# A change to a kernel

A Trainium2 kernel in raw Bass. Each change is traced through the code before it is run; then its result is given, and at the end why.

## The inputs

From the reference program:

~~~python
kernel_name = 'mk_decoder_preln_d1_seqx_r8_9339b6'
~~~

The reference program's inputs, by name, type and shape:

~~~text
x: float32 [16, 256, 128]
ctx_768: float32 [16, 1601, 96]
L0_attn_w_q: float32 [128, 128]
L0_attn_b_q: float32 [128]
L0_attn_w_k: float32 [128, 128]
L0_attn_b_k: float32 [128]
L0_attn_w_v: float32 [128, 128]
L0_attn_b_v: float32 [128]
L0_attn_w_out: float32 [128, 128]
L0_attn_b_out: float32 [128]
L0_xattn_Wq: float32 [128, 1024]
L0_xattn_Wk: float32 [96, 1024]
L0_xattn_Wv: float32 [96, 1024]
L0_xattn_Wo: float32 [1024, 128]
L0_xattn_bo: float32 [128]
L0_ffn_attention_mask: float32 [4, 1, 512, 512]
L0_ffn_position_ids: int32 [4, 512]
L0_ffn_router_w: float32 [128, 1]
L0_ffn_router_b: float32 [1]
L0_ffn_wq: float32 [128, 128]
L0_ffn_wk: float32 [128, 128]
L0_ffn_wv: float32 [128, 128]
L0_ffn_wo: float32 [128, 128]
L0_ffn_w1: float32 [128, 512]
L0_ffn_w2: float32 [512, 128]
L0_ffn_ln1: float32 [128]
L0_ffn_ln2: float32 [128]
~~~

## The kernel

This version passes the check below. Parts that the changes do not touch are left out, as marked.

~~~python
from collections import namedtuple
from contextlib import ExitStack
import numpy as np
import concourse.bass as bass
from concourse import mybir
F32 = mybir.dt.float32
BF16 = mybir.dt.bfloat16
F16 = mybir.dt.float16
I32 = mybir.dt.int32
ALU = mybir.AluOpType
ACT = mybir.ActivationFunctionType
AX_X = mybir.AxisListType.X
AX_XY = mybir.AxisListType.XY
P = 128
B, S, D = 16, 256, 128
T = S // P
NC, DC = 1601, 96
H, DH = 16, 64
KT = 13
KP = -(-NC // KT)
KFULL = NC - (KP - 1) * KT
EVEN_ROWS = KP // 16 * 16
HP = H // 2
QD = 4
MC = H * DC // P
QC = MC // QD
W2 = 2 * S
TILES = HP * KT
TOTAL = B * TILES
LAST_PAIRS = TOTAL // 2 - 4
F = 512
FH, FD = 16, 8
CAP = S // 8
NSEL = CAP - 1
MB, MS = 4, 512
NG = B // 4
LN_EPS, RMS_EPS = 1e-5, 1e-6
ROPE_BASE = 10000.0
PRING = 10
ERING = 12
AV_LAG = 8
ROUND_LAG = 2
LO_LAG = 4
NQ = 4
NKEY = KT * KP // NQ
EARLY = 4
SA_SCALE = float(D) ** -0.5
TURN = (6.28125, 0.00193500518798828125, 3.0199159819560e-07)
MAGIC = 1.5 * 2.0 ** 23
REST = 2.0 ** -6
KEEP = 1.0 - REST
SHIFT = 6
EXPONENT = 0x7F800000
SHIFT_ROW = 4096.0
LEAST = -3.0e38
UNREAD = 32
PI = 3.1415925
Step = namedtuple("Step", "kind a i")
def self_attention(b):
    return [(k, b) for k in ("ln_stats0", "ln0", "sa_t", "sa_qk", "sa_v", "sa_s", "sa_turn", "sa_o",
                             "ln_stats1", "sa_n2", "sa_f")]
def chosen(gq):
    kinds = ((1, "c_gather"), (0, "c_rs1"), (0, "c_ra1"), (1, "c_turn"), (1, "c_qkm"), (0, "c_rope"), (1, "c_val"),
             (1, "c_tqk"), (0, "c_keys"), (1, "c_sc"), (1, "c_texp"), (0, "c_den"), (1, "c_att"), (1, "c_tatt"),
             (1, "c_po"), (0, "c_rs2"), (0, "c_ra2"), (1, "c_thid"), (1, "c_up"), (1, "c_down"))
    return [(u, (k, gq)) for u, k in kinds] + [(1, ("c_scat", gq, b4)) for b4 in range(4)]
SA_PLACES = (5, 8, 10, 12, 30, 32, 56)
SEL_PLACE = 35
TURN_PLACES = (55, 60, 62, 64)
SIGMA_PLACE = 68
CHOSEN_PLACES = (82, 83, 84, 87, 94)
LATER = {
    "act": {"c_gather": 1, "c_sc": 5, "c_tatt": 1, "c_texp": -1, "c_turn": -1, "sa_f": 1, "sa_qk": 1,
            "sa_turn": 1},
    "dve": {"c_att": -2, "c_ra2": -1, "c_rope": 2, "c_rs1": 1, "c_scat": 1, "c_thid": 2, "keys": 1,
            "ln_stats1": -2, "norm": 1, "proj": 1, "sel_rank": 1},
    "pool": {"c_rs1": 1, "c_rs2": -2, "c_turn": 4, "ln_stats0": 3, "ln_stats2": -1, "norm": 3},
}
Q_LEAD, MAX_LEAD, ROW_LEAD = 38, 35, 9
FIRST_HEADS = ((2, 4, 0, 6, 8), (4, 8, 7, 19, 20), (8, 12, 20, 40, 43), (12, 16, 43, 66, 69))
def beside_plan():
    at = {}
    for gq in range(NG - 1):
        places = iter([TILES * b + k for b in range(4 * gq + 4, 4 * gq + 8) for k in CHOSEN_PLACES])
        n = 0
        for uses_bank, step in chosen(gq):
            n = next(p for p in places if p > n) if uses_bank else n + 1
            at.setdefault(n // TILES, []).append((n % TILES, step))
    return at
def transposes_of(b):
    return [("ctx_t", b, part, t0, min(t0 + 7, KT)) for part in range(2) for t0 in (0, 7)]
def context_of(b):
    return [(k, b, x) for k in ("ctx_hi", "ctx_lo") for x in range(2)]
def spread(steps, first, last):
    return [(first + k * (last - first + 1) // len(steps), step) for k, step in enumerate(steps)]
def maximum(n, ht):
    return [("diff", n, ht), ("base", n, ht), ("fold", n, ht)]
def ahead(n):
    if n == 0:
        todo = [(max(KT * hp - Q_LEAD, 5 * hp - 5), ("q", n, hp)) for hp in range(2, HP)]
        groups = FIRST_HEADS
    else:
        todo = [(KT * hp - Q_LEAD, ("q", n, hp)) for hp in range(HP)]
        firsts = [(h, KT * h // 2) for h in range(0, H, EARLY)]
        groups = [(h, h + EARLY, k - MAX_LEAD, k - ROW_LEAD - 3, k - ROW_LEAD) for h, k in firsts]
    for h0, h1, start, end, row in groups:
# ... lines 107 to 110 left out
def plan(b, beside):
    n = b + 1
    todo = [(k, step) for k, step in ahead(b) if k >= 0]
    if b >= 1:
        after = AV_LAG + KT + 5
# ... lines 116 to 119 left out
        todo += [(9, ("ln_stats0", 1)), (12, ("ln0", 1))]
        todo += [(10 + 4 * x, ("load_x", x)) for x in range(2, B)] + [(72, ("load_rest",))]
        todo += [(10, ("ctx_max", 1)), (18, ("sigma", 1)), (22, ("ctx_scale", 1))]
    if b + 2 < B:
        todo += [(SIGMA_PLACE - 10, ("ctx_max", b + 2)), (SIGMA_PLACE, ("sigma", b + 2)),
                 (SIGMA_PLACE + 2, ("ctx_scale", b + 2))]
        todo += [(96, ("ln_stats0", b + 2)), (101, ("ln0", b + 2))]
# ... lines 127 to 137 left out
    stats, norm, turn, qk, val, sc, probs, att, stats1, norm1, x2 = self_attention(0)
# ... lines 139 to 157 left out
def whole_order(engine):
    shift = LATER.get(engine, {})
    out, stream = [], []
    def put(n, kind, *a):
        stream.append((n + shift.get(kind, 0), len(stream), (kind, *a)))
    out += opening(engine)
    groups, todo = beside_plan(), []
    for n in range(TOTAL + AV_LAG):
        b, k = n // TILES, n % TILES
        if k == 0 and b < B:
            todo = plan(b, groups)
        if k == AV_LAG + (29 if b == 0 else 12) and b + 2 < B:
            put(n, "load_ctx", b + 2)
        if n < TOTAL:
            put(n, "st", n)
        late = n - AV_LAG
        if late >= 1 and late % KT == 1:
            put(n, "av", late - 1)
        if late >= 0 and late % KT:
            put(n, "av", late)
        if n % 2 and ROUND_LAG <= n < TOTAL + ROUND_LAG:
            put(n, "round", n // 2 - ROUND_LAG // 2)
        if n % 2 and LO_LAG <= n < TOTAL + LO_LAG:
            put(n, "lo", n // 2 - LO_LAG // 2)
        while todo and todo[0][0] <= k and b < B:
            put(n, *todo.pop(0)[1])
        done = n - AV_LAG - (KT - 1)
        if done >= 2 and (done - 2) % KT == 0:
            put(n, "norm", (done - 2) // KT)
        for late, step in ((-1, ("turn_u", 0)), (1, ("turn_u", 1)), (5, ("proj",))):
            late += KT
            if done >= late and (done - late) % (2 * KT) == KT:
                quad = (done - late) // (2 * KT)
                put(n, step[0], quad // QD, quad % QD, *step[1:])
    out += [step for _, _, step in sorted(stream)]
    out += [("norm", B * HP - 1), ("turn_u", B - 1, QD - 1, 0), ("turn_u", B - 1, QD - 1, 1), ("proj", B - 1, QD - 1)]
    out += [("ln_stats2", B - 1), ("sel_w", B - 1), ("sel_row", B - 1)]
    out += [("sel_count", B - 1, 0), ("sel_count", B - 1, 1), ("sel_rank", B - 1)]
    out += [step for _, step in chosen(NG - 1)]
    seen, steps = {}, []
    for kind, *a in out:
        seen[kind] = seen.get(kind, 0) + 1
        steps.append(Step(kind, tuple(a), seen[kind]))
    return steps
SPARE = {
    "sa_t": "sa_xT", "sa_qk": "sa_k", "sa_v": "sa_vp", "sa_s": "sa_ex", "sa_turn": "sa_exT", "sa_o": "sa_x1",
    "sa_f": "x2_lo", "wvo": "crow", "ctx_t": "ct", "q": "q_lo", "placemax": "pm_hi", "turn_u": "ut", "proj": "pj_x",
    "sigma": "sg_max", "gtop": "gt_max",
    "sel_row": "sel_cnt", "c_gather": "cg_mr", "c_turn": "c_mrT", "c_qkm": "c_qk", "c_val": "c_vx", "c_tqk": "c_fqk",
    "c_sc": "c_sc0", "c_texp": "c_eT", "c_att": "c_on", "c_tatt": "c_oT", "c_po": "c_xa", "c_thid": "c_gs",
    "c_up": "c_ht", "c_down": "c_x2", "c_scat": "c_out",
}
class Waits:
    def __init__(self, eng):
        self.eng, self.seen = eng, {}
    def wait_ge(self, sem, value):
        if self.seen.get(id(sem), 0) < value:
            self.eng.wait_ge(sem, value)
            self.seen[id(sem)] = value
def build(nc, a, out):
    with ExitStack() as ctx:
        def sb(name, shape, dt=F32, until=ctx):
            return until.enter_context(nc.sbuf_tensor(name, shape, dt))
        sems = {}
        def sg(name):
            if name not in sems:
                sems[name] = ctx.enter_context(nc.semaphore(name))
            return sems[name]
        pe, act, dve, pool, sp = nc.tensor, nc.scalar, nc.vector, nc.gpsimd, nc.sync
        PS = ctx.enter_context(nc.psum_tensor("PS", [P, 8, 512], F32))
# ... lines 228 to 233 left out
        headmask = sb("headmask", [P, FH])
# ... lines 235 to 242 left out
        fwq = sb("fwq", [P, 2, P])
        fwv = sb("fwv", [P, P])
        fwo = sb("fwo", [P, P])
        fw1 = sb("fw1", [P, F])
        fw2 = sb("fw2", [P, F // P, P])
        ln1r = sb("ln1r", [P, P])
        ln2r = sb("ln2r", [P, P])
        rwr = sb("rwr", [P, P])
        rbc = sb("rbc", [P, 1])
        posi = sb("posi", [P, MB, T], I32)
        msk = sb("msk", [P, MB, T, S])
        X = sb("X", [P, B * T, D])
        XW = D + 1 + FD
        X3 = sb("X3", [P, 4, T, XW])
        GT = sb("GT", [P, 4, T, CAP])
# ... lines 258 to 269 left out
        XS = sb("XS", [P, XW])
# ... lines 271 to 273 left out
        ss = sb("ss", [P, 2])
        hn = sb("hn", [P, D])
        sq = sb("sq", [P, D])
        hnT = sb("hnT", [P, P])
        QK = sb("QK", [P, 2, FH, 2, FD // 2])
        QR = sb("QR", [P, 2, FH, 2, FD // 2])
        rt = sb("rt", [P, 2, 2 * FH, FD // 2])
        fqkT = sb("fqkT", [P, 2, P])
        VX = sb("VX", [P, 4, FH // 4, 32])
        KX = sb("KX", [P, 4, FH, CAP])
        SC = sb("SC", [P, FH, CAP])
        fmx = sb("fmx", [P, FH])
        fden = sb("fden", [P, FH])
        ON = sb("ON", [P, FH, FD])
        oT = sb("oT", [P, P])
        XA = sb("XA", [P, D])
# ... lines 290 to 292 left out
        HT = spread_keys[:, 0, :].rearrange("p (f n) -> p f n", n=P)
        eT = spread_keys[:, 1, :].rearrange("p (h q) -> p h q", q=P)
        hn4 = spread_keys[:, 2, :].rearrange("p (b r k) -> p b r k", b=4, r=4)
        GS = spread_keys[:, 3, 0:T * P].rearrange("p (t q) -> p t q", q=P)
        X2T = sb("X2T", [P, 2, 2, S], F16)
        G = sb("G", [P, 2, H, DC], F16)
        M = sb("M", [P, MC, D])
# ... lines 300 to 305 left out
        AH = sb("AH", [DC + 1, H * S], F16)
        AL = sb("AL", [DC, H * S], F16)
        KD = [sb(f"KD{i}", [DC, 2 * NKEY], F16) for i in range(2)]
# ... lines 309 to 319 left out
        U = [sb(f"U{i}", [P, 4, DC + 1]) for i in range(2)]
        Un = [sb(f"Un{i}", [P, T, 4, DC]) for i in range(2)]
        UT = sb("UT", [P, T, QC, P])
# ... lines 323 to 343 left out
        PF = sb("PF", [KP, PRING, W2])
        EH = sb("EH", [KP, ERING, W2], F16)
        EL = sb("EL", [KP, ERING, W2], F16)
# ... lines 347 to 351 left out
        rows = [slice(32 * b4, 32 * b4 + 32) for b4 in range(4)]
        GM_BANKS = ((2, 3, 6, 0), (4, 5, 2, 6))
        HEAD_BANKS = (7, 6, 0, 1)
        TAIL_BANKS = (0, 1, 2, 3, 4, 6, 7)
        LAST_TURN = ("turn_u", B - 1, QD - 1, 1)
        LAST_SUMS = B * HP - 1
        G2 = G[:, :, :, :].rearrange("p w (j e) c -> p w e j c", e=2)
        M_CHUNKS = [of for m in range(HP // 2)
                    for of in (((2 * m, 0),), ((2 * m, P), (2 * m + 1, -64)), ((2 * m + 1, 64),))]
        CONST_IDENT, CONST_TURNS, CONST_ALL = 5, 12, 28
        HALVES = (slice(0, 7), slice(7, KT))
        BUSY = {("sa_t", 0): 9, ("sa_qk", 0): 2, ("sa_o", 0): 1, ("sa_f", 0): 4, ("q", 0, 0): 4, ("diff", 0, 0): 3,
# ... lines 364 to 368 left out
                ("c_scat", NG - 1, 0): 2}
        STREAM_BUSY = {}
        for gq in range(NG - 1):
            STREAM_BUSY |= {("base", 4 * gq + 6, 7): 3, ("c_thid", gq): 3, ("c_scat", gq, 0): 2}
        BUSY_LATER = (("sa_f", 0), ("q", 0, 0), *((k, 0, ht) for k in ("diff", "base") for ht in range(4)))
        order = whole_order("pe")
        orders = {e: whole_order(e) for e in ("act", "dve", "pool")}
# ... lines 376 to 380 left out
        M_PLACED = {}
# ... lines 382 to 385 left out
        def rounded(p):
            if p >= LAST_PAIRS:
                return sg("eh_act"), p - LAST_PAIRS + LAST_PAIRS // 4 + 1
            return (sg("eh_act"), p // 4 + 1) if p % 4 == 0 else (sg("eh_dve"), p // 4 * 3 + p % 4)
        def lowered(p):
            return (sg("lo_dve"), p - LAST_PAIRS + 1) if p >= LAST_PAIRS else (sg("lo_pool"), p + 1)
        def bank_of(s):
            k = spare_place[(s.kind, *s.a)]
            if k < head_upto:
                return HEAD_BANKS[k % 4]
            if (s.kind, *s.a) == LAST_TURN:
                return 2
            return 7 if k < tail_from else TAIL_BANKS[(k - tail_from) % 7]
        def left(s):
            return sg(SPARE[s.kind]), s.i * (T if s.kind == "sel_row" else 1)
        def last_of_head(bank):
            return left([s for k, s in enumerate(spare[:head_upto]) if HEAD_BANKS[k % 4] == bank][-1])
        def freed(s):
            k = spare_place[(s.kind, *s.a)]
            if k == head_upto:
                return last_of_head(7)
            if (s.kind, *s.a) == LAST_TURN:
                return sg("relu"), len(fold_of)
            before = k - 4 if k < head_upto else k - 1 if k < tail_from else k - 7
            if before < 0 or tail_from <= k < tail_from + 6:
                return None
            if k == tail_from + 6:
                before = tail_from - 1
            return left(spare[before])
        fold_of = {s.a: s.i for s in order if s.kind == "fold"}
        def tensor_program():
            w = Waits(pe)
            def bank_free(s):
                k = spare_place[(s.kind, *s.a)]
                if tail_from <= k < tail_from + 6:
                    w.wait_ge(sg("un_last"), 1)
                    w.wait_ge(sg("relu"), len(fold_of))
                    w.wait_ge(sg("fold"), len(fold_of))
                    w.wait_ge(sg("ex"), TOTAL)
                elif freed(s):
                    w.wait_ge(*freed(s))
                return bank_of(s)
            w.wait_ge(sg("const"), CONST_IDENT)
            wide = identb[:, :].rearrange("p (o c) -> p o c", o=1).to_broadcast([P, 4, P])
            def keep_busy(*step):
                bank = 6 if step in BUSY_LATER else 5
                if step in BUSY_LATER:
                    w.wait_ge(*last_of_head(6))
                for _ in range(BUSY.get(step, 0)):
                    pe.matmul(PS[:, bank, :], identb[:, :], wide, start=True, stop=True)
            def keep_busy_until_scores(n, *step):
                w.wait_ge(sg("ex"), n - 1)
                for _ in range(STREAM_BUSY[step]):
                    pe.matmul(PS[:, 4 + n % 2, :], identb[:, :], wide, start=True, stop=True)
            scored = 0
            for s in order:
# ... lines 442 to 670 left out
                elif k == "c_turn":
                    w.wait_ge(sg("c_hn1"), i)
                    w.wait_ge(sg("cg_mr"), i)
                    kb = bank_free(s)
                    pe.transpose(PS[:, kb, 0:P], hn[:, :], ident[:, :])
                    for t in range(T):
                        m = pe.transpose(PS[:, kb, (1 + t) * P:(2 + t) * P], mrow[:, t:S:T], ident[:, :])
                    m.then_inc(sg("ctn_mm"), 1)
                elif k == "c_qkm":
                    w.wait_ge(sg("c_mrT"), i)
                    w.wait_ge(sg("in_fw"), 160)
                    kb = bank_free(s)
                    for b4 in range(4):
                        for t in range(T):
                            pe.matmul(PS[rows[b4], kb, 0:CAP], mrT[:, t, rows[b4]], GT[:, b4, t, :],
                                      start=(t == 0), stop=(t == T - 1))
                    pe.matmul(PS[:, kb, S:2 * S], hnT[:, :], fwq[:, :, :], start=True, stop=True).then_inc(sg("cq_mm"), 1)
                elif k == "c_val":
                    w.wait_ge(sg("c_hn4"), i)
                    kb = bank_free(s)
                    for b4 in range(4):
                        m = pe.matmul(PS[:, kb, b4 * P:(b4 + 1) * P], hn4[:, b4, :, :].rearrange("p r k -> p (r k)"),
                                      fwv[:, :], start=True, stop=True)
                    m.then_inc(sg("cv_mm"), 1)
                elif k == "c_tqk":
                    w.wait_ge(sg("c_rope"), i)
                    kb = bank_free(s)
                    for wh in range(2):
                        m = pe.transpose(PS[:, kb, wh * P:(wh + 1) * P],
                                         QR[:, wh, :, :, :].rearrange("p h u f -> p (h u f)"), ident[:, :])
                    m.then_inc(sg("ctq_mm"), 1)
                elif k == "c_sc":
                    kb = bank_free(s)
                    for b4 in range(4):
                        w.wait_ge(sg("c_kx"), 4 * i - 3 + b4)
                        m = pe.matmul(PS[rows[b4], kb, :], fqkT[:, 0, rows[b4]], KX[:, b4, :, :], start=True, stop=True)
                    m.then_inc(sg("csc_mm"), 1)
                elif k == "c_texp":
                    w.wait_ge(sg("c_exp"), i)
# ... lines 710 to 732 left out
                elif k == "c_thid":
# ... lines 734 to 736 left out
                    for t in range(T):
                        pe.transpose(PS[:, kb, (1 + t) * P:(2 + t) * P], GTt[:, t, :], ident[:, :])
                    pe.transpose(PS[:, kb, 0:P], hn[:, :], ident[:, :]).then_inc(sg("cth_mm"), 1)
                elif k == "c_up":
                    w.wait_ge(sg("c_hn2T"), i)
                    kb = bank_free(s)
                    for f in range(F // P):
                        m = pe.matmul(PS[:, kb, f * P:(f + 1) * P], fw1[:, f * P:(f + 1) * P], hn2T[:, :],
                                      start=True, stop=True)
# ... lines 746 to 761 left out
        def scalar_program():
# ... lines 763 to 770 left out
            for s in orders["act"]:
# ... lines 772 to 875 left out
                elif k == "gsplit":
                    q, = s.a
                    w.wait_ge(sg("g_scale"), q + 1)
                    for even in range(2):
                        g = PS[:, GM_BANKS[q][even], :].rearrange("p (h c) -> p h c", c=P)[:, :, 0:DC]
                        act.activation(G2[:, 0, even, 4 * q:4 * q + 4, :], g, ACT.Copy,
                                       scale=gkeep[:, q:q + 1]).then_inc(sg("g_hi"), 1)
                elif k == "trig":
                    w.wait_ge(sg("trig_in"), 1)
                    act.activation(trig[:, :, :, :, :], trig[:, :, :, :, :], ACT.Sin).then_inc(sg("trig"), 1)
                elif k == "c_gather":
                    w.wait_ge(sg("cg_mm"), i)
                    w.wait_ge(sg("cg_xs"), i)
                    act.activation(mrow[:, :], PS[:, bank_of(s), S:2 * S], ACT.Copy).then_inc(sg("cg_mr"), 1)
                elif k == "c_turn":
                    w.wait_ge(sg("ctn_mm"), i)
                    act.activation(hnT[:, :], PS[:, bank_of(s), 0:P], ACT.Copy).then_inc(sg("c_hnT"), 1)
                elif k == "c_qkm":
                    w.wait_ge(sg("cq_mm"), i)
                    w.wait_ge(sg("c_msel"), i)
                    act.activation(QK[:, :, :, :, :].rearrange("p w h u f -> p (w h u f)"),
                                   PS[:, bank_of(s), S:2 * S], ACT.Copy).then_inc(sg("c_qk"), 1)
                elif k == "c_tqk":
                    w.wait_ge(sg("ctq_mm"), i)
                    act.activation(fqkT[:, :, :], PS[:, bank_of(s), 0:2 * P].rearrange("p (w q) -> p w q", q=P),
                                   ACT.Copy).then_inc(sg("c_fqk"), 1)
                elif k == "c_sc":
                    w.wait_ge(sg("c_scs"), i)
                    act.activation(SC[:, :, 0:NSEL], SC[:, :, 0:NSEL], ACT.Exp).then_inc(sg("c_exp"), 1)
                elif k == "c_texp":
                    w.wait_ge(sg("cte_mm"), i)
                    act.activation(eT[:, :, :], PS[:, bank_of(s), :].rearrange("p (h q) -> p h q", q=P),
                                   ACT.Copy).then_inc(sg("c_eT"), 1)
                    if s.a[0] == NG - 1:
                        w.wait_ge(sg("const"), CONST_IDENT)
# ... lines 911 to 922 left out
        def vector_program():
# ... lines 924 to 926 left out
            def own_step():
                nonlocal own
                own += 1
                return sg("dve_step"), 1
            def own_steps():
                return sg("dve_step"), own
            spilled = 0
            def spill():
                nonlocal spilled
                spilled += 1
                return unread[:, spilled % UNREAD:spilled % UNREAD + 1]
            def normalize(which, b, dst_of, done):
                w.wait_ge(sg(f"ln_rstd{which}"), b + 1)
                for t in range(T):
                    m = dve.tensor_scalar(dst_of(t), X[:, T * b + t, :], mv[:, which, t, 0:1], None, ALU.subtract, ALU.add,
                                          accum_out=spill())
                m.then_inc(*own_step())
                w.wait_ge(*own_steps())
                for t in range(T):
                    m = dve.tensor_scalar(dst_of(t), dst_of(t), rstd[:, which, t:t + 1], None, ALU.mult, ALU.add,
                                          accum_out=spill())
                m.then_inc(sg(done), 1)
            def scale_queries(b, halves):
                j = b % 4
                w.wait_ge(sg("sigma"), b + 1)
                w.wait_ge(sg("g_scale"), halves.stop)
                dve.tensor_scalar(qscale[:, :, j, halves], gback[:, :, halves], u_scale[:, j:j + 1], None, ALU.mult, ALU.add,
                                  accum_out=spill()).then_inc(sg("q_scale"), 1)
            for s in orders["dve"]:
# ... lines 956 to 1262 left out
                elif k == "c_gather":
                    w.wait_ge(sg("cg_mm"), i)
                    dve.tensor_copy(XS[:, :], PS[:, bank_of(s), 0:XW]).then_inc(sg("cg_xs"), 1)
                elif k in ("c_rs1", "c_rs2"):
                    n = int(k[-1])
                    x = XS[:, 0:D] if n == 1 else XA[:, :]
                    w.wait_ge(sg("cg_xs" if n == 1 else "c_xa"), i)
                    dve.tensor_tensor_reduce(out=sq[:, :], in0=x, in1=x, scale=1.0, scalar=0.0, op0=ALU.mult,
                                             op1=ALU.add, accum_out=ss[:, n - 1:n]).then_inc(sg(f"c_ss{n}"), 1)
                elif k in ("c_ra1", "c_ra2"):
                    n = int(k[-1])
                    x, gain = (XS[:, 0:D], ln1r) if n == 1 else (XA[:, :], ln2r)
                    w.wait_ge(sg(f"c_rms{n}"), i)
                    w.wait_ge(sg("in_rows"), 64)
                    dve.scalar_tensor_tensor(out=hn[:, :], in0=x, scalar=ss[:, n - 1:n], in1=gain[:, :], op0=ALU.mult,
                                             op1=ALU.mult, accum_out=spill()).then_inc(sg(f"c_hn{n}"), 1)
                elif k == "c_turn":
                    w.wait_ge(sg("ctn_mm"), i)
                    w.wait_ge(sg("c_hnT"), i)
                    dve.tensor_copy(mrT[:, :, :], PS[:, bank_of(s), P:(1 + T) * P].rearrange(
                        "p (t q) -> p t q", q=P)).then_inc(sg("c_mrT"), 1)
                elif k == "c_qkm":
                    w.wait_ge(sg("cq_mm"), i)
                    dve.tensor_copy(msel[:, :], PS[:, bank_of(s), 0:CAP]).then_inc(sg("c_msel"), 1)
                elif k == "c_rope":
                    w.wait_ge(sg("c_qk"), i)
                    src = QK[:, :, :, :, :].rearrange("p w h u f -> p (w h) u f")
                    dst = QR[:, :, :, :, :].rearrange("p w h u f -> p (w h) u f")
                    c0 = D + 1
                    co, si = (XS[:, c0 + x * FD // 2:c0 + (x + 1) * FD // 2].rearrange("p (o f) -> p o f", o=1)
                              .to_broadcast([P, 2 * FH, FD // 2]) for x in range(2))
                    for half in range(2):
                        dve.tensor_tensor_reduce(out=dst[:, :, half, :], in0=src[:, :, half, :], in1=co, scale=1.0, scalar=0.0,
                                                 op0=ALU.mult, op1=ALU.add, accum_out=spill())
                    for half in range(2):
                        m = dve.tensor_tensor_reduce(out=rt[:, half, :, :], in0=src[:, :, 1 - half, :], in1=si, scale=1.0,
                                                     scalar=0.0, op0=ALU.mult, op1=ALU.add, accum_out=spill())
                    m.then_inc(*own_step())
                    w.wait_ge(*own_steps())
                    dve.tensor_tensor_reduce(out=dst[:, :, 0, :], in0=dst[:, :, 0, :], in1=rt[:, 0, :, :], scale=1.0,
                                             scalar=LEAST, op0=ALU.subtract, op1=ALU.max, accum_out=spill())
                    dve.tensor_tensor_reduce(out=dst[:, :, 1, :], in0=dst[:, :, 1, :], in1=rt[:, 1, :, :], scale=1.0,
                                             scalar=0.0, op0=ALU.add, op1=ALU.add,
                                             accum_out=spill()).then_inc(sg("c_rope"), 1)
                elif k == "c_val":
                    w.wait_ge(sg("cv_mm"), i)
                    dve.tensor_tensor(VX[:, :, :, :].rearrange("p b h n -> p (b h) n"),
                                      PS[:, bank_of(s), :].rearrange("p (b n) -> p b n", n=32),
                                      blockmask[:, :].rearrange("p (o n) -> p o n", o=1).to_broadcast([P, FH, 32]),
                                      ALU.mult).then_inc(sg("c_vx"), 1)
                elif k == "c_keys":
                    w.wait_ge(sg("c_fqk"), i)
                    for b4 in range(4):
                        dve.tensor_tensor_reduce(
                            out=KX[:, b4, :, :],
                            in0=fqkT[:, 1, rows[b4]].rearrange("p (o k) -> p o k", o=1).to_broadcast([P, FH, CAP]),
                            in1=headmask[:, :].rearrange("p (h o) -> p h o", o=1).to_broadcast([P, FH, CAP]),
                            scale=1.0, scalar=0.0, op0=ALU.mult, op1=ALU.add,
                            accum_out=spill()).then_inc(sg("c_kx"), 1)
                elif k == "c_sc":
                    w.wait_ge(sg("csc_mm"), i)
                    w.wait_ge(sg("const"), CONST_ALL)
                    dve.scalar_tensor_tensor(
                        out=SC[:, :, 0:NSEL],
                        in0=PS[:, bank_of(s), :].rearrange("p (h k) -> p h k", k=CAP)[:, :, 0:NSEL],
                        scalar=float(FD) ** -0.5,
                        in1=msel[:, 0:NSEL].rearrange("p (o k) -> p o k", o=1).to_broadcast([P, FH, NSEL]),
                        op0=ALU.mult, op1=ALU.add).then_inc(sg("c_sc0"), 1)
                    w.wait_ge(sg("c_sc0"), i)
                    dve.tensor_reduce(fmx[:, :], SC[:, :, 0:NSEL], AX_X, ALU.max).then_inc(*own_step())
                    w.wait_ge(*own_steps())
                    dve.tensor_tensor_reduce(out=SC[:, :, 0:NSEL], in0=SC[:, :, 0:NSEL],
                                             in1=fmx[:, :].rearrange("p (h o) -> p h o", o=1).to_broadcast([P, FH, NSEL]),
                                             scale=1.0, scalar=LEAST, op0=ALU.subtract, op1=ALU.max,
                                             accum_out=spill()).then_inc(sg("c_scs"), 1)
                elif k == "c_den":
                    w.wait_ge(sg("c_exp"), i)
                    dve.tensor_reduce(fden[:, :], SC[:, :, 0:NSEL], AX_X, ALU.add).then_inc(*own_step())
                    w.wait_ge(*own_steps())
                    dve.reciprocal(fden[:, :], fden[:, :]).then_inc(sg("c_den"), 1)
                elif k == "c_att":
                    w.wait_ge(sg("cat_mm"), i)
                    w.wait_ge(sg("c_den"), i)
                    dve.tensor_tensor(ON[:, :, :], PS[:, bank_of(s), 0:P].rearrange("p (n d) -> p n d", d=FD),
                                      fden[:, :].rearrange("p (h o) -> p h o", o=1).to_broadcast([P, FH, FD]),
# ... lines 1348 to 1350 left out
                    dve.tensor_tensor(XA[:, :], PS[:, bank_of(s), 0:D], XS[:, 0:D], ALU.add).then_inc(sg("c_xa"), 1)
# ... lines 1352 to 1371 left out
            def const(*made_now):
                nonlocal made
                for ins in made_now:
                    made += 1
                    ins.then_inc(sg("const"), 1)
            def const_ready():
                w.wait_ge(sg("const"), made)
            roots = 0
            def rsqrt(dst, var, n, scale, eps, done):
                nonlocal roots
                roots += 1
                pool.tensor_scalar(dst, var, scale, eps, ALU.mult, ALU.add).then_inc(sg("pool_eps"), 1)
                w.wait_ge(sg("pool_eps"), roots)
                pool.tensor_tensor(dst, dst, minus_half[:, 0:n], ALU.pow).then_inc(sg(done), 1)
# ... lines 1386 to 1468 left out
        def sync_program():
            w = Waits(sp)
            def row(name):
                return a[name].rearrange("(o n) -> o n", o=1).to_broadcast([P, a[name].shape[0]])
            def load_x(b):
                sp.dma_start(X4[:, b, :, :], x_dram[:, b, :, :]).then_inc(sg(f"in_x{min(b, 2)}"), 16)
            def load_context(b):
                c, upto = a["ctx_768"], (KP - 1) * KT
                if b >= 1:
                    w.wait_ge(sg("c_split"), 2 * b)
                whole = c[b, 0:upto, :].rearrange("(p t) d -> p t d", t=KT)
                for ps in (slice(0, EVEN_ROWS), slice(EVEN_ROWS, KP - 1)):
                    sp.dma_start(Cf[ps, :, :], whole[ps, :, :]).then_inc(sg("in_ctx"), 16)
                sp.dma_start(Cf[KP - 1:KP, 0:KFULL, :],
                             c[b, upto:NC, :].rearrange("(o t) d -> o t d", o=1)).then_inc(sg("in_ctx"), 16)
                sp.dma_start(Cf[KP - 1:KP, KFULL:KT, :],
                             c[b, NC - (KT - KFULL):NC, :].rearrange("(o t) d -> o t d", o=1)).then_inc(sg("in_ctx"), 16)
# ... lines 1486 to 1499 left out
            for js in halves:
                sp.dma_start(xWo[:, js, :], a["xWo"].rearrange("(j p) n -> p j n", p=P)[:, js, :]).then_inc(
                    sg("in_xm"), 16)
                for e in range(2):
                    sp.dma_start(wvd[DH * e:DH * e + DH, js, 64 + DC * e:64 + DC * e + DC],
                                 a["xWvT"].rearrange("(j e p) n -> e p j n", e=2, p=DH)[e, :, js, :]).then_inc(
                        sg("in_xm"), 16)
            for n, t in (("ln1", ln1r), ("ln2", ln2r)):
                sp.dma_start(t[:, :], row(n)).then_inc(sg("in_rows"), 16)
            sp.dma_start(rwr[:, :], a["router_w"].rearrange("n o -> o n").to_broadcast([P, P])).then_inc(sg("in_rows"), 16)
            sp.dma_start(rbc[:, :], row("router_b")).then_inc(sg("in_rows"), 16)
            for s in order:
                k, i = s.kind, s.i
# ... lines 1513 to 1542 left out
_NAMES = {
# ... lines 1544 to 1550 left out
_TRANSPOSED = {
# ... lines 1552 to 1554 left out
def kernel(**inputs):
# ... lines 1556 to 1559 left out
    for names, flip in ((_NAMES, False), (_TRANSPOSED, True)):
        for name, source in names.items():
# ... lines 1562 to 1564 left out
            aps[name] = nc.dram_tensor(f"in_{name}", v.shape, mybir.dt.from_np(v.dtype), kind="ExternalInput").ap()
    out = nc.dram_tensor("out_x", (B, S, D), F32, kind="ExternalOutput").ap()
# ... lines 1567 to 1570 left out
~~~

## The check

Each version is built for the chip and then run in the instruction-level simulator with its race detector on. The run must end, and the outputs must be finite and agree with the reference within bounds. A version can fail by a data race, a semaphore race, a deadlock, NaN or inf, wrong values, a read of memory that it has not written, or a refusal by the build. The simulator fills memory that was never written with NaN and refuses most reads of bytes that still belong to an earlier tile. The race detector takes semaphore waits and drains, with what follows from them, as order. Queue order serves between TensorE's matmuls and transposes, except in the row-tile case below; on another engine it does not order a compute instruction's write after an earlier compute instruction's read, whatever the distance. It also counts as data races, when nothing orders them, two engines on one PSUM bank and 32-partition quadrant, reads included; two matmuls from different row tiles of one tiling mode into one bank and quadrant; and two Pool instructions in which different Q7 cores both read or both write the same 16 partitions, the cores being counted from each operand's start partition. A wait on an engine's compute instruction covers its earlier compute instructions. Most reads of SBUF or PSUM bytes last written under another tensor's name are refused, padding included.

## Change 1, to the kernel above

~~~diff
--- before.py
+++ after.py
@@ -60,8 +60,8 @@
     return [(k, b) for k in ("ln_stats0", "ln0", "sa_t", "sa_qk", "sa_v", "sa_s", "sa_turn", "sa_o",
                              "ln_stats1", "sa_n2", "sa_f")]
 def chosen(gq):
-    kinds = ((1, "c_gather"), (0, "c_rs1"), (0, "c_ra1"), (1, "c_turn"), (1, "c_qkm"), (0, "c_rope"), (1, "c_val"),
-             (1, "c_tqk"), (0, "c_keys"), (1, "c_sc"), (1, "c_texp"), (0, "c_den"), (1, "c_att"), (1, "c_tatt"),
+    kinds = ((1, "c_gather"), (0, "c_rs1"), (0, "c_ra1"), (1, "c_turn"), (1, "c_qkm"), (1, "c_val"),
+             (1, "c_tqk"), (1, "c_sc"), (1, "c_texp"), (0, "c_den"), (1, "c_att"), (1, "c_tatt"),
              (1, "c_po"), (0, "c_rs2"), (0, "c_ra2"), (1, "c_thid"), (1, "c_up"), (1, "c_down"))
     return [(u, (k, gq)) for u, k in kinds] + [(1, ("c_scat", gq, b4)) for b4 in range(4)]
 SA_PLACES = (5, 8, 10, 12, 30, 32, 56)
@@ -120,6 +120,8 @@
         todo += [(9, ("ln_stats0", 1)), (12, ("ln0", 1))]
         todo += [(10 + 4 * x, ("load_x", x)) for x in range(2, B)] + [(72, ("load_rest",))]
         todo += [(10, ("ctx_max", 1)), (18, ("sigma", 1)), (22, ("ctx_scale", 1))]
+    if b == 1:
+        todo += [(90, ("gains",))]
     if b + 2 < B:
         todo += [(SIGMA_PLACE - 10, ("ctx_max", b + 2)), (SIGMA_PLACE, ("sigma", b + 2)),
                  (SIGMA_PLACE + 2, ("ctx_scale", b + 2))]
@@ -203,8 +205,8 @@
     "sa_t": "sa_xT", "sa_qk": "sa_k", "sa_v": "sa_vp", "sa_s": "sa_ex", "sa_turn": "sa_exT", "sa_o": "sa_x1",
     "sa_f": "x2_lo", "wvo": "crow", "ctx_t": "ct", "q": "q_lo", "placemax": "pm_hi", "turn_u": "ut", "proj": "pj_x",
     "sigma": "sg_max", "gtop": "gt_max",
-    "sel_row": "sel_cnt", "c_gather": "cg_mr", "c_turn": "c_mrT", "c_qkm": "c_qk", "c_val": "c_vx", "c_tqk": "c_fqk",
-    "c_sc": "c_sc0", "c_texp": "c_eT", "c_att": "c_on", "c_tatt": "c_oT", "c_po": "c_xa", "c_thid": "c_gs",
+    "sel_row": "sel_cnt", "c_gather": "cg_mr", "c_turn": "c_mrT", "c_qkm": "c_rope", "c_val": "c_vx", "c_tqk": "c_kx",
+    "c_sc": "c_scs", "c_texp": "c_eT", "c_att": "c_on", "c_tatt": "c_oT", "c_po": "c_xa", "c_thid": "c_gs",
     "c_up": "c_ht", "c_down": "c_x2", "c_scat": "c_out",
 }
 class Waits:
@@ -245,8 +247,7 @@
         fwo = sb("fwo", [P, P])
         fw1 = sb("fw1", [P, F])
         fw2 = sb("fw2", [P, F // P, P])
-        ln1r = sb("ln1r", [P, P])
-        ln2r = sb("ln2r", [P, P])
+        gains = sb("gains", [P, 2])
         rwr = sb("rwr", [P, P])
         rbc = sb("rbc", [P, 1])
         posi = sb("posi", [P, MB, T], I32)
@@ -275,10 +276,8 @@
         hn = sb("hn", [P, D])
         sq = sb("sq", [P, D])
         hnT = sb("hnT", [P, P])
-        QK = sb("QK", [P, 2, FH, 2, FD // 2])
         QR = sb("QR", [P, 2, FH, 2, FD // 2])
-        rt = sb("rt", [P, 2, 2 * FH, FD // 2])
-        fqkT = sb("fqkT", [P, 2, P])
+        fqT = sb("fqT", [P, P])
         VX = sb("VX", [P, 4, FH // 4, 32])
         KX = sb("KX", [P, 4, FH, CAP])
         SC = sb("SC", [P, FH, CAP])
@@ -397,7 +396,7 @@
                 return 2
             return 7 if k < tail_from else TAIL_BANKS[(k - tail_from) % 7]
         def left(s):
-            return sg(SPARE[s.kind]), s.i * (T if s.kind == "sel_row" else 1)
+            return sg(SPARE[s.kind]), s.i * {"sel_row": T, "c_tqk": 4}.get(s.kind, 1)
         def last_of_head(bank):
             return left([s for k, s in enumerate(spare[:head_upto]) if HEAD_BANKS[k % 4] == bank][-1])
         def freed(s):
@@ -678,7 +677,7 @@
                     m.then_inc(sg("ctn_mm"), 1)
                 elif k == "c_qkm":
                     w.wait_ge(sg("c_mrT"), i)
-                    w.wait_ge(sg("in_fw"), 160)
+                    w.wait_ge(sg("gained"), 1)
                     kb = bank_free(s)
                     for b4 in range(4):
                         for t in range(T):
@@ -687,6 +686,7 @@
                     pe.matmul(PS[:, kb, S:2 * S], hnT[:, :], fwq[:, :, :], start=True, stop=True).then_inc(sg("cq_mm"), 1)
                 elif k == "c_val":
                     w.wait_ge(sg("c_hn4"), i)
+                    w.wait_ge(sg("gained"), 1)
                     kb = bank_free(s)
                     for b4 in range(4):
                         m = pe.matmul(PS[:, kb, b4 * P:(b4 + 1) * P], hn4[:, b4, :, :].rearrange("p r k -> p (r k)"),
@@ -703,7 +703,7 @@
                     kb = bank_free(s)
                     for b4 in range(4):
                         w.wait_ge(sg("c_kx"), 4 * i - 3 + b4)
-                        m = pe.matmul(PS[rows[b4], kb, :], fqkT[:, 0, rows[b4]], KX[:, b4, :, :], start=True, stop=True)
+                        m = pe.matmul(PS[rows[b4], kb, :], fqT[:, rows[b4]], KX[:, b4, :, :], start=True, stop=True)
                     m.then_inc(sg("csc_mm"), 1)
                 elif k == "c_texp":
                     w.wait_ge(sg("c_exp"), i)
@@ -739,6 +739,7 @@
                     pe.transpose(PS[:, kb, 0:P], hn[:, :], ident[:, :]).then_inc(sg("cth_mm"), 1)
                 elif k == "c_up":
                     w.wait_ge(sg("c_hn2T"), i)
+                    w.wait_ge(sg("gained"), 1)
                     kb = bank_free(s)
                     for f in range(F // P):
                         m = pe.matmul(PS[:, kb, f * P:(f + 1) * P], fw1[:, f * P:(f + 1) * P], hn2T[:, :],
@@ -883,6 +884,12 @@
                 elif k == "trig":
                     w.wait_ge(sg("trig_in"), 1)
                     act.activation(trig[:, :, :, :, :], trig[:, :, :, :, :], ACT.Sin).then_inc(sg("trig"), 1)
+                elif k == "gains":
+                    w.wait_ge(sg("in_fw"), 160)
+                    w.wait_ge(sg("in_rows"), 64)
+                    act.activation(fwq[:, :, :], fwq[:, :, :], ACT.Copy, scale=gains[:, 0:1])
+                    act.activation(fwv[:, :], fwv[:, :], ACT.Copy, scale=gains[:, 0:1])
+                    act.activation(fw1[:, :], fw1[:, :], ACT.Copy, scale=gains[:, 1:2]).then_inc(sg("gained"), 1)
                 elif k == "c_gather":
                     w.wait_ge(sg("cg_mm"), i)
                     w.wait_ge(sg("cg_xs"), i)
@@ -890,15 +897,9 @@
                 elif k == "c_turn":
                     w.wait_ge(sg("ctn_mm"), i)
                     act.activation(hnT[:, :], PS[:, bank_of(s), 0:P], ACT.Copy).then_inc(sg("c_hnT"), 1)
-                elif k == "c_qkm":
-                    w.wait_ge(sg("cq_mm"), i)
-                    w.wait_ge(sg("c_msel"), i)
-                    act.activation(QK[:, :, :, :, :].rearrange("p w h u f -> p (w h u f)"),
-                                   PS[:, bank_of(s), S:2 * S], ACT.Copy).then_inc(sg("c_qk"), 1)
                 elif k == "c_tqk":
                     w.wait_ge(sg("ctq_mm"), i)
-                    act.activation(fqkT[:, :, :], PS[:, bank_of(s), 0:2 * P].rearrange("p (w q) -> p w q", q=P),
-                                   ACT.Copy).then_inc(sg("c_fqk"), 1)
+                    act.activation(fqT[:, :], PS[:, bank_of(s), 0:P], ACT.Copy).then_inc(sg("c_fqT"), 1)
                 elif k == "c_sc":
                     w.wait_ge(sg("c_scs"), i)
                     act.activation(SC[:, :, 0:NSEL], SC[:, :, 0:NSEL], ACT.Exp).then_inc(sg("c_exp"), 1)
@@ -1271,11 +1272,10 @@
                                              op1=ALU.add, accum_out=ss[:, n - 1:n]).then_inc(sg(f"c_ss{n}"), 1)
                 elif k in ("c_ra1", "c_ra2"):
                     n = int(k[-1])
-                    x, gain = (XS[:, 0:D], ln1r) if n == 1 else (XA[:, :], ln2r)
+                    x = XS[:, 0:D] if n == 1 else XA[:, :]
                     w.wait_ge(sg(f"c_rms{n}"), i)
-                    w.wait_ge(sg("in_rows"), 64)
-                    dve.scalar_tensor_tensor(out=hn[:, :], in0=x, scalar=ss[:, n - 1:n], in1=gain[:, :], op0=ALU.mult,
-                                             op1=ALU.mult, accum_out=spill()).then_inc(sg(f"c_hn{n}"), 1)
+                    dve.tensor_scalar(hn[:, :], x, ss[:, n - 1:n], None, ALU.mult, ALU.add,
+                                      accum_out=spill()).then_inc(sg(f"c_hn{n}"), 1)
                 elif k == "c_turn":
                     w.wait_ge(sg("ctn_mm"), i)
                     w.wait_ge(sg("c_hnT"), i)
@@ -1284,57 +1284,49 @@
                 elif k == "c_qkm":
                     w.wait_ge(sg("cq_mm"), i)
                     dve.tensor_copy(msel[:, :], PS[:, bank_of(s), 0:CAP]).then_inc(sg("c_msel"), 1)
-                elif k == "c_rope":
-                    w.wait_ge(sg("c_qk"), i)
-                    src = QK[:, :, :, :, :].rearrange("p w h u f -> p (w h) u f")
+                    src = PS[:, bank_of(s), S:2 * S].rearrange("p (n u f) -> p n u f", u=2, f=FD // 2)
                     dst = QR[:, :, :, :, :].rearrange("p w h u f -> p (w h) u f")
+                    rt = PS[:, bank_of(s), 0:S].rearrange("p (u n f) -> p u n f", u=2, f=FD // 2)
                     c0 = D + 1
                     co, si = (XS[:, c0 + x * FD // 2:c0 + (x + 1) * FD // 2].rearrange("p (o f) -> p o f", o=1)
                               .to_broadcast([P, 2 * FH, FD // 2]) for x in range(2))
-                    for half in range(2):
-                        dve.tensor_tensor_reduce(out=dst[:, :, half, :], in0=src[:, :, half, :], in1=co, scale=1.0, scalar=0.0,
-                                                 op0=ALU.mult, op1=ALU.add, accum_out=spill())
-                    for half in range(2):
-                        m = dve.tensor_tensor_reduce(out=rt[:, half, :, :], in0=src[:, :, 1 - half, :], in1=si, scale=1.0,
-                                                     scalar=0.0, op0=ALU.mult, op1=ALU.add, accum_out=spill())
-                    m.then_inc(*own_step())
-                    w.wait_ge(*own_steps())
-                    dve.tensor_tensor_reduce(out=dst[:, :, 0, :], in0=dst[:, :, 0, :], in1=rt[:, 0, :, :], scale=1.0,
-                                             scalar=LEAST, op0=ALU.subtract, op1=ALU.max, accum_out=spill())
-                    dve.tensor_tensor_reduce(out=dst[:, :, 1, :], in0=dst[:, :, 1, :], in1=rt[:, 1, :, :], scale=1.0,
-                                             scalar=0.0, op0=ALU.add, op1=ALU.add,
-                                             accum_out=spill()).then_inc(sg("c_rope"), 1)
+                    w.wait_ge(sg("c_msel"), i)
+                    dve.tensor_tensor(dst[:, :, 0, :], src[:, :, 0, :], co, ALU.mult)
+                    dve.tensor_tensor(dst[:, :, 1, :], src[:, :, 1, :], co, ALU.mult)
+                    dve.tensor_tensor(rt[:, 0, :, :], src[:, :, 1, :], si, ALU.mult)
+                    dve.tensor_tensor(rt[:, 1, :, :], src[:, :, 0, :], si, ALU.mult).then_inc(*own_step())
+                    w.wait_ge(*own_steps())
+                    dve.tensor_tensor(dst[:, :, 0, :], dst[:, :, 0, :], rt[:, 0, :, :], ALU.subtract)
+                    dve.tensor_tensor(dst[:, :, 1, :], dst[:, :, 1, :], rt[:, 1, :, :], ALU.add).then_inc(sg("c_rope"), 1)
                 elif k == "c_val":
                     w.wait_ge(sg("cv_mm"), i)
                     dve.tensor_tensor(VX[:, :, :, :].rearrange("p b h n -> p (b h) n"),
                                       PS[:, bank_of(s), :].rearrange("p (b n) -> p b n", n=32),
                                       blockmask[:, :].rearrange("p (o n) -> p o n", o=1).to_broadcast([P, FH, 32]),
                                       ALU.mult).then_inc(sg("c_vx"), 1)
-                elif k == "c_keys":
-                    w.wait_ge(sg("c_fqk"), i)
+                elif k == "c_tqk":
+                    w.wait_ge(sg("ctq_mm"), i)
+                    w.wait_ge(sg("c_fqT"), i)
                     for b4 in range(4):
-                        dve.tensor_tensor_reduce(
-                            out=KX[:, b4, :, :],
-                            in0=fqkT[:, 1, rows[b4]].rearrange("p (o k) -> p o k", o=1).to_broadcast([P, FH, CAP]),
-                            in1=headmask[:, :].rearrange("p (h o) -> p h o", o=1).to_broadcast([P, FH, CAP]),
-                            scale=1.0, scalar=0.0, op0=ALU.mult, op1=ALU.add,
-                            accum_out=spill()).then_inc(sg("c_kx"), 1)
+                        keys = PS[:, bank_of(s), P + 32 * b4:P + 32 * b4 + 32]
+                        dve.tensor_tensor(KX[:, b4, :, :],
+                                          keys.rearrange("p (o k) -> p o k", o=1).to_broadcast([P, FH, CAP]),
+                                          headmask[:, :].rearrange("p (h o) -> p h o", o=1).to_broadcast([P, FH, CAP]),
+                                          ALU.mult).then_inc(sg("c_kx"), 1)
                 elif k == "c_sc":
                     w.wait_ge(sg("csc_mm"), i)
                     w.wait_ge(sg("const"), CONST_ALL)
+                    scores = PS[:, bank_of(s), :].rearrange("p (h k) -> p h k", k=CAP)[:, :, 0:NSEL]
                     dve.scalar_tensor_tensor(
-                        out=SC[:, :, 0:NSEL],
-                        in0=PS[:, bank_of(s), :].rearrange("p (h k) -> p h k", k=CAP)[:, :, 0:NSEL],
-                        scalar=float(FD) ** -0.5,
+                        out=scores, in0=scores, scalar=float(FD) ** -0.5,
                         in1=msel[:, 0:NSEL].rearrange("p (o k) -> p o k", o=1).to_broadcast([P, FH, NSEL]),
-                        op0=ALU.mult, op1=ALU.add).then_inc(sg("c_sc0"), 1)
-                    w.wait_ge(sg("c_sc0"), i)
-                    dve.tensor_reduce(fmx[:, :], SC[:, :, 0:NSEL], AX_X, ALU.max).then_inc(*own_step())
-                    w.wait_ge(*own_steps())
-                    dve.tensor_tensor_reduce(out=SC[:, :, 0:NSEL], in0=SC[:, :, 0:NSEL],
-                                             in1=fmx[:, :].rearrange("p (h o) -> p h o", o=1).to_broadcast([P, FH, NSEL]),
-                                             scale=1.0, scalar=LEAST, op0=ALU.subtract, op1=ALU.max,
-                                             accum_out=spill()).then_inc(sg("c_scs"), 1)
+                        op0=ALU.mult, op1=ALU.add).then_inc(*own_step())
+                    w.wait_ge(*own_steps())
+                    dve.tensor_reduce(fmx[:, :], scores, AX_X, ALU.max).then_inc(*own_step())
+                    w.wait_ge(*own_steps())
+                    dve.tensor_tensor(SC[:, :, 0:NSEL], scores,
+                                      fmx[:, :].rearrange("p (h o) -> p h o", o=1).to_broadcast([P, FH, NSEL]),
+                                      ALU.subtract).then_inc(sg("c_scs"), 1)
                 elif k == "c_den":
                     w.wait_ge(sg("c_exp"), i)
                     dve.tensor_reduce(fden[:, :], SC[:, :, 0:NSEL], AX_X, ALU.add).then_inc(*own_step())
@@ -1504,8 +1496,8 @@
                     sp.dma_start(wvd[DH * e:DH * e + DH, js, 64 + DC * e:64 + DC * e + DC],
                                  a["xWvT"].rearrange("(j e p) n -> e p j n", e=2, p=DH)[e, :, js, :]).then_inc(
                         sg("in_xm"), 16)
-            for n, t in (("ln1", ln1r), ("ln2", ln2r)):
-                sp.dma_start(t[:, :], row(n)).then_inc(sg("in_rows"), 16)
+            for j, n in enumerate(("ln1", "ln2")):
+                sp.dma_start(gains[:, j:j + 1], a[n].rearrange("(p o) -> p o", o=1)).then_inc(sg("in_rows"), 16)
             sp.dma_start(rwr[:, :], a["router_w"].rearrange("n o -> o n").to_broadcast([P, P])).then_inc(sg("in_rows"), 16)
             sp.dma_start(rbc[:, :], row("router_b")).then_inc(sg("in_rows"), 16)
             for s in order:
~~~

### Trace

1. The diff, hunk by hunk:
- `chosen`: drops `c_rope` and `c_keys`; `c_val` follows `c_qkm` and `c_sc` follows `c_tqk`. Places and bank order depend on this list.
- `plan`: `gains` at place 90 of b == 1.
- `SPARE`: `c_qkm` is left by `c_rope`, `c_tqk` by `c_kx`, `c_sc` by `c_scs`.
- Buffers: `ln1r`, `ln2r`, `QK`, `rt`, `fqkT` go; `gains` [P,2] and `fqT` [P,P] come.
- `left`: factor 4 for `c_tqk`.
- PE: `c_qkm`, `c_val`, `c_up` wait `gained`; `c_sc` reads `fqT`.
- ACT: new `gains` scales `fwq`, `fwv`, `fw1`; the `c_qkm` copy goes; `c_tqk` copies only columns 0:P.
- DVE: `c_ra*` without gain; rope inside `c_qkm` with `rt` in PSUM; key spread inside `c_tqk`; `c_sc` works in PSUM.
- SP: two [P,1] loads on `in_rows`.

2. Gains arithmetic. The partition of `fwq`, `fwv` and `fw1` is the contraction index, the partition of `hnT`, `hn4` and `hn2T`. A per-partition `scale=gains[:, 0:1]` therefore multiplies the same feature that `ln1r` did. `in_rows` still gets 2 + 1 + 1 DMAs, 64. ACT waits for both 160 and 64 before the scaling. PE's later reads of the other `in_fw` weights follow through `gained`. The placement of the `in_fw` loads is left out, so nothing is claimed about it.

3. Rope in PSUM. The bank has 512 columns: `msel` source 0:32, `rt` 0:256, `src` 256:512. `rt` has u=2, n=32, f=4, which is 256 elements. Does `rt` overwrite the `msel` source too soon? `w.wait_ge(sg("c_msel"), i)` comes first. Each `tensor_tensor` has one PSUM input, as the Trainium skill's PSUM page requires, and the output is fp32. The in-place `dst` pass follows `own_steps()`, whose increment is on the fourth product. PE reads `QR` after `c_rope`, and the next use of the bank waits for `c_rope`, after the last `rt` read.

4. `c_tqk`. ACT reads 0:P, DVE reads P:2P of the same bank. Can they collide? DVE waits `c_fqT` first. `c_kx` rises by 4 per group, matching `left` = 4i and PE's `4 * i - 3 + b4`. `fqT` is read after `c_kx`, which follows `c_fqT`. Its next write by ACT comes after `c_scs` of the previous group, itself after `csc_mm`.

5. `c_sc`. `scores` is written in place, reduced and subtracted, each behind `own_steps()`. All 128 rows and 512 columns of the bank were written by the four matmuls. The old `SC` contents were read by PE before `cat_mm`, which DVE's earlier `c_att` awaited. `c_scs` frees the bank after the last read.

6. `c_ra1`/`c_ra2`: `tensor_scalar` with a pointer scalar, `None` and `accum_out` has the same form as in `normalize`. No fault here.

7. Now the order lists, since `chosen` feeds `beside_plan`. `CHOSEN_PLACES = (82, 83, 84, 87, 94)`, TILES = 8 * 13 = 104. Group 0 uses b = 4..7.
 Before: gather 82, rs1 83, ra1 84, turn 87, qkm 94, rope 95; then in b = 5: val 82, tqk 83, keys 84, sc 87, texp 94, den 95; in b = 6: att 82, tatt 83, po 84, rs2 85, ra2 86, thid 87, up 94; in b = 7: down 82 and scatters 83, 84, 87, 94.
 After: b = 4 as before up to qkm 94; b = 5: val 82, tqk 83, then sc takes the next place above 83, which is 84; texp 87, den 88, att 94; b = 6: tatt 82, po 83, rs2 84, ra2 85, thid 87, up 94; b = 7 unchanged. The iterator does not run out.

8. Each engine sorts by `n + shift.get(kind, 0)`. Does the compacted list keep each engine's dependence order? For ACT, `LATER["act"]` has `"c_sc": 5` and `"c_texp": -1`, unchanged.
 Before: `c_sc` 87 + 5 = 92, `c_texp` 94 - 1 = 93, so `c_sc` goes first.
 After, with b = 5 starting at n = 520: `c_sc` 520 + 84 + 5 = 609; `c_texp` 520 + 87 - 1 = 606. `sorted(stream)` puts `c_texp` ahead of `c_sc` in ACT's program.

9. What does ACT's `c_texp` need? `w.wait_ge(sg("cte_mm"), i)` with i = 1. By the counter names and the printed first line, PE's `c_texp` begins with `w.wait_ge(sg("c_exp"), i)`, i = 1, ahead of its transposes. `c_exp` is incremented by ACT's `c_sc` branch: `act.activation(SC..., ACT.Exp).then_inc(sg("c_exp"), 1)`. That instruction is now behind the wait on `cte_mm`. The cycle is ACT `c_texp` → PE `c_texp` → ACT `c_sc`, which is queued behind ACT `c_texp`. ACT's stream is in order, so `c_sc` cannot overtake.

10. Could the left-out lines of `plan` move these steps? A common offset leaves the difference of keys alone. The difference of places is 3 and the shifts need more than 6 to keep the order; before it was 7. The drain loop `while todo and todo[0][0] <= k` puts each step at its place when the list is in order. Only the last group, appended after the sort in `chosen(NG - 1)`, keeps the right order, and it comes later.

11. Other shifts. DVE: `c_sc` 84, den 88, att 94 - 2 = 92, in order. DVE `c_ra2` 85 - 1 = 84 after `c_rs2` 84 and `c_po` 83: the tie at 84 is broken by stream position, rs2 first. ACT `c_turn` 86 after gather 83, fine. Pool `c_turn` 91 and `c_rs2` 82 only wait on other engines; its body is left out.

12. Weighing. The data path of the rewrite holds up under its waits. The order inversion on ACT for groups 0 to 2 is fixed at build time, independent of timing, and met in group 0 around tile 606. The forecast is a deadlock: ACT waits for `cte_mm`, PE for `c_exp`, and the rest stop behind them.

Verdict before the run: it deadlocks (chance of passing: 4 in 100).

### Result

The version deadlocked.

~~~text
DeadlockException: Deadlock detected!
simulate(): machine quiescent with 7 timeline(s) still parked — deadlock:
  Core 0: ACT waits for PE, PE waits for ACT.
  Core 0: ACT is stuck at I-29867 (Activation, kernel.py:908): cte_mm (Sem182) is 0 and must be >= 1. PE I-9852 (Matmult, kernel.py:712) would add 1, but comes 4 instructions after I-9848, where PE is stuck; 3 more instructions would add to it.
  Core 0: PE is stuck at I-9848 (EventSemaphore, just before kernel.py:712): c_exp (Sem180) is 0 and must be >= 1. ACT I-29877 (Activation, kernel.py:905) would add 1, but comes 6 instructions after I-29867, where ACT is stuck; 3 more instructions would add to it.
  Core 0: SP is stuck at I-45143 (EventSemaphore, just before kernel.py:1524): pm_hi (Sem146) is 25 and must be >= 26. ACT I-29904 (Activation, kernel.py:835) would add 1, but comes 22 instructions after I-29867, where ACT is stuck; 39 more instructions would add to it.
  Core 0: DVE is stuck at I-37194 (EventSemaphore, just before kernel.py:987): relu (Sem139) is 198 and must be >= 199. ACT I-29872 (Activation, kernel.py:806) would add 1, but comes 3 instructions after I-29867, where ACT is stuck; 313 more instructions would add to it.
  Core 0: PL is stuck at I-42527 (EventSemaphore, just before kernel.py:1435): ex (Sem150) is 607 and must be >= 608. ACT I-29869 (Activation, kernel.py:784) would add 1, but comes 1 instruction after I-29867, where ACT is stuck; 1056 more instructions would add to it.
~~~

## Trying a fix

Steps 8 and 9 found it. ACT I-29867 (line 908) is `c_texp` at key 606, waiting for `cte_mm`; PE I-9848 waits for `c_exp`; the increment, I-29877 (line 905), belongs to `c_sc` at 609. A repair must give ACT's `c_sc` a shift of at most 2.

~~~diff
--- before.py
+++ after.py
@@ -71,5 +71,5 @@
 CHOSEN_PLACES = (82, 83, 84, 87, 94)
 LATER = {
-    "act": {"c_gather": 1, "c_sc": 5, "c_tatt": 1, "c_texp": -1, "c_turn": -1, "sa_f": 1, "sa_qk": 1,
+    "act": {"c_gather": 1, "c_sc": 2, "c_tatt": 1, "c_texp": -1, "c_turn": -1, "sa_f": 1, "sa_qk": 1,
             "sa_turn": 1},
     "dve": {"c_att": -2, "c_ra2": -1, "c_rope": 2, "c_rs1": 1, "c_scat": 1, "c_thid": 2, "keys": 1,
~~~

Both ACT keys become 606 in group 0, and the stream position puts `c_sc`, queued at tile 604, before `c_texp`, queued at 607. Groups 1 and 2 repeat this with the same places. DVE's `c_sc` stays at 604, so `c_scs` can arrive. The new risk is a later wait that the deadlock hid: DVE's `c_att` now sits at place 92, two tiles before PE's, and the values were never compared. The printed waits show no second cycle. Chance of passing: 85 in 100.

The patched version passed the check.

The pass confirms that the new order ends the deadlock, and that the hidden later waits and the values hold in the simulator; the patched version was not run on a chip. It cures the fault and keeps the whole change, giving up only ACT's later place for `c_sc`. "A repair must give ACT's `c_sc` a shift of at most 2" is too wide: it takes `c_texp` to stay at -1. `"c_rope": 2` in `LATER["dve"]` is now unused.

## Why change 1 failed

Each engine meets its waits in list order, so on ACT `c_sc`, which raises the count that PE's `c_texp` awaits, has to stand before ACT's `c_texp`. The rule comes from the code and the message. Before the change the distance of 7 between the two places protected the shifts 5 and -1. The Trainium skill's hang page lists unsatisfiable waits as a cause of hangs, so a chip would hang too (not run).

The trace in hindsight. Steps 8 and 9 decided it. Step 10 is false in "the shifts need more than 6 to keep the order": a distance of exactly 6 ties the keys, and `len(stream)` then keeps `c_sc` first, so 6 is enough. The patched version passes on such a tie, with both keys at 606. The new distance is 3, so the finding stood. Step 5 is loose in "each behind `own_steps()`": the in-place write waits for `csc_mm` and `const`, and only the reduction and the subtraction wait for `own_steps()`. Step 11 says that Pool's two steps "only wait on other engines"; their body is left out, and the printed Pool helper `rsqrt` waits for Pool's own `pool_eps`, so that claim is unsupported. Step 9 took the raising of `cte_mm` from left-out PE lines by its name, and the message confirms it. The failing run stopped before ACT's `c_sc` of group 0 and compared no outputs, so it did not test the PSUM score arithmetic of step 5; the patched version keeps that arithmetic and passes.

To carry over. When steps are removed from a list whose positions feed per-engine shifts, recompute every shifted key, ties included, and check that the waits and each engine's list order form no cycle. Include pairs on one engine where one step needs the other only through a second engine, as here through PE.
